# A change to a kernel

A Trainium2 kernel in raw Bass. Each change is traced through the code before it is run; then its result is given, and at the end why.

## The inputs

The reference program's inputs, by name, type and shape:

~~~text
L0_attn_x: float32 [2, 1024, 512]
L0_attn_Wq: float32 [512, 512]
L0_attn_bq: float32 [512]
L0_attn_Bq: float32 [16, 512]
L0_attn_Aq: float32 [512, 16]
L0_attn_Wk: float32 [512, 512]
L0_attn_bk: float32 [512]
L0_attn_Bk: float32 [16, 512]
L0_attn_Ak: float32 [512, 16]
L0_attn_Wv: float32 [512, 512]
L0_attn_bv: float32 [512]
L0_attn_Bv: float32 [16, 512]
L0_attn_Av: float32 [512, 16]
L0_attn_Wo: float32 [512, 512]
L0_attn_bo: float32 [512]
L0_attn_Bo: float32 [16, 512]
L0_attn_Ao: float32 [512, 16]
L0_ffn_Wg: float32 [512, 8]
L0_ffn_W1: float32 [8, 512, 704]
L0_ffn_W3: float32 [8, 512, 704]
L0_ffn_W2: float32 [8, 704, 512]
L0_ffn_sw1: float32 [512, 704]
L0_ffn_sw3: float32 [512, 704]
L0_ffn_sw2: float32 [704, 512]
~~~

## The kernel

This version passes the check below. Parts that the changes do not touch are left out, as marked.

~~~python
from contextlib import ExitStack
import concourse.bass as bass
from concourse import mybir
F32 = mybir.dt.float32
FR = mybir.dt.float32r
BF16 = mybir.dt.bfloat16
U32 = mybir.dt.uint32
ACT = mybir.ActivationFunctionType
ALU = mybir.AluOpType
AX = mybir.AxisListType
P = 128
B, L, D = 2, 1024, 512
T = B * L
NT = T // P
DC = D // P
HEADS = 16
HD = D // HEADS
# ... lines 18 to 24 left out
E = 8
CAP = T // E
F = 704
FC = 6
# ... lines 29 to 32 left out
class Arena:
    def __init__(self, nc, start, end):
        self.nc, self.at, self.end = nc, start, end
    def __call__(self, name, shape, dt):
        size = mybir.dt.size(dt)
        for n in shape[1:]:
            size *= n
        t = self.nc.alloc_sbuf_tensor_at(name, shape, dt, offset=self.at)
        self.at += (size + 31) // 32 * 32
        assert self.at <= self.end, (name, self.at, self.end)
        return t
class Chain:
    def __init__(self, eng, sem, base=0):
        self.eng, self.sem, self.base, self.k = eng, sem, base, 0
# ... lines 47 to 55 left out
def smax_uses(ahead, start=0, stop=HG * HALF // P * 2):
    return [("smax", ahead, hh, qt, n) for hh in range(HG) for qt in range(HALF // P) for n in range(2)][start:stop]
# ... lines 58 to 62 left out
def half_uses(slot, last):
    odd = slot % 2
    plan = [[] for _ in range(KC)]
    if not (last and slot == 3):
# ... lines 67 to 70 left out
    if not (last and slot >= 2):
# ... lines 72 to 77 left out
class Half:
    def __init__(self, g, h, last=False):
        self.g, self.h, self.slot, self.last = g, h, h % 4, last
        self.b, self.hf = self.slot // 2, h % 2
        self.first = isinstance(g, int) and g == 0 and h == 0
        self.plan, self.proj = half_uses(self.slot, last), {} if last else half_proj(self.slot)
        self.uses = [u for kc in self.plan for u in kc]
        self.start = len(PRO_USES) + sum(n_uses(i, last) for i in range(h))
        before = len(PRO_USES) if self.first else n_uses(h + 3, last and h > 0)
        self.before = before
    def halves(self, per, plus=0):
        return self.g * (4 * per) + (self.h * per + plus)
    def units(self, per, plus=0):
        return self.g * (2 * per) + (self.h // 2 * per + plus)
# ... lines 92 to 97 left out
    def projected(self, plus=0):
        return self.units(4, len(PRO_PROJ) + self.h % 2 + plus)
# ... lines 100 to 104 left out
    def after(self, kc, hh):
# ... lines 106 to 109 left out
def n_uses(h, last):
    return sum(len(kc) for kc in half_uses(h % 4, last))
GROUP_USES = sum(n_uses(i, False) for i in range(4))
def all_halves(eng, half, end):
    half(Half(0, 0))
    with eng.Fori(0, NG - 1) as g:
# ... lines 116 to 121 left out
CONV_OWN = {0: ((13, 5), (2, 4)), 1: ((2, 5),)}
FIRST_PROJ = {1: 0, 2: 1, 3: 2}
FIRST = {0: ((13, 3), (2, 0), (2, 1)), 1: ((13, 4), (2, 2)), 2: ((13, 5), (2, 3)), 3: ((2, 4),), 4: ((2, 5),)}
def tail(c):
    return 0 if c < FC - 1 else P - FTAIL
def emit(nc, ctx, x, W, bias, bo, Bm, Am, Wg, W1, W3, W2, sw1, sw3, sw2, out):
    sems = {}
    def sem(name):
        if name not in sems:
            sems[name] = ctx.enter_context(nc.semaphore(name))
        return sems[name]
    bank = [ctx.enter_context(nc.psum_tensor(f"bank{i}", [P, 512], F32))[:] for i in range(8)]
    work, score_bank = bank[0:WORK], bank[WORK:WORK + SCORE]
    pj, ov, dn = bank[5:8]
    wt_d = nc.dram_tensor("wt_d", [4, 2, P, DC, D], F32).ap()
# ... lines 137 to 142 stand in the diff
    v_rows = v_d.rearrange("(t p) d -> p t d", p=P)
    attn_cols = attn_d.rearrange("(c p) t -> p c t", p=P)
    keep = Arena(nc, (nc.sbuf_base + 31) // 32 * 32, nc.sbuf_usable_end)
    xT = [keep(f"xT{s}", [P, DC, T], FR) for s in ("hi", "lo")]
    ident = keep("ident", [P, P], F32)
    ones32 = keep("ones32", [P, HD], F32)
    zeros = keep("zeros", [P, D // 8], F32)
    region = keep.at
    V_BYTES = KC * P * 4
    att = Arena(nc, region, nc.sbuf_usable_end)
    Qs = [att("Qs0", [P, HG, L], FR)]
# ... lines 154 to 159 left out
    mx = [att(f"mx{i}", [P, 16, 2], F32) for i in range(2)]
# ... lines 161 to 170 left out
    stp = Arena(nc, overlay, att.at)
    w_raw = [stp(f"w_raw{i}", [P, DC, D], F32) for i in range(2)]
    xin = [stp(f"xin{i}", [P, D], F32) for i in range(4)]
    w_stage = [[stp(f"w_stage{i}{s}", [P, D], FR) for s in ("hi", "lo")] for i in range(2)]
    wv = [stp(f"wv{s}", [P, DC, D], FR) for s in ("hi", "lo")]
    bv_bc = stp("bv_bc", [P, D], F32)
    v_sb = [stp(f"v_sb{i}", [P, D], F32) for i in range(2)]
    lora_a = stp("lora_a", [P, 4, DC, RANK], F32)
    lora_b = stp("lora_b", [P, D], F32)
    lora_at = stp("lora_at", [P, D], F32)
    early = Arena(nc, region, small_at - V_BYTES)
    wo = [early(f"wo{s}", [P, DC, D], FR) for s in ("hi", "lo")]
    at_in = [early(f"at_in{i}", [P, DC, P], F32) for i in range(4)]
    xr = [early(f"xr{i}", [P, D], F32) for i in range(4)]
    at = [[early(f"at{i}{s}", [P, DC, P], FR) for s in ("hi", "lo")] for i in range(2)]
    bo_bc = early("bo_bc", [P, D], F32)
    early_end = early.at
    w13 = [[early(f"w13_{c}{s}", [P, 2, DC, P], FR) for s in ("hi", "lo")] for c in range(2)]
    wg_raw = early("wg_raw", [P, DC, E], F32)
    st6 = early("st6", [P, 4, 6], F32)
    mv = early("mv", [P, 4, 2], F32)
    ln_v, ln_s, ln_r, ln_t = (early(f"ln_{n}", [P, 4], F32) for n in "vsrt")
# ... lines 193 to 204 stand in the diff
    raw13 = [late(f"raw13_{i}", [P, 2, DC, P], F32) for i in range(2)]
    w13 += [[late(f"w13_{c}{s}", [P, 2, DC, P], FR) for s in ("hi", "lo")] for c in (2, 3)]
    xdi = [late(f"xdi{i}", [P, D], F32) for i in range(2)]
    late_at = late.at
    w13 += [[late(f"w13_{c}{s}", [P, 2 if c < FC - 1 else 1, DC, P], FR) for s in ("hi", "lo")] for c in (4, 5)]
    gate = Arena(nc, late_at, late.at)
    wgp = [gate(f"wgp{s}", [P, DC, P], FR) for s in ("hi", "lo")]
    lgT = gate("lgT", [E, T], F32)
    ffn = Arena(nc, region, early_end)
    w2 = [ffn(f"w2{s}", [P, FC, D], FR) for s in ("hi", "lo")]
    sa = [ffn(f"sa{i}", [P, 512], F32) for i in range(2)]
# ... lines 216 to 223 stand in the diff
    def w_bank(k):
        return bank[(4 if k < 3 * DC else WORK) + k % 2]
    def x1_bank(t):
        return bank[(2, 3)[t % 2]] if t < NT - 4 else bank[(4, 5)[t % 2]]
    def cols(i, j):
        return bass.ds(i * 512 + j * P, P)
    def up_cols(wd, c):
        return wd.rearrange("(c p) h -> p c h", p=P)[:, :, c * P:min((c + 1) * P, F)]
    @block.sync
    def _(sp):
        def value(e):
            return e if isinstance(e, int) else sp.snap(e)
# ... lines 236 to 250 left out
        sp.dma_start(bv_bc[:], bias[2].rearrange("(o d) -> o d", o=1).to_broadcast([P, D])).then_inc(sem("bv_ld"), 16)
# ... lines 252 to 256 left out
        def load_slot(c):
            for m in (1, 0):
                for s in range(2):
                    sp.dma_start(f32(Wsl[:, m, s]), wt_d[m, s][:, :, bass.ds(c, P)]).then_inc(sem("qk"[m] + "_ld"), 16)
                sp.dma_start(bcol[:, m:m + 1],
                             bias[m][bass.ds(c, P)].rearrange("(p o) -> p o", o=1)).then_inc(sem("qk"[m] + "_ld"), 16)
        def load_v(b, c):
            sp.dma_start(V[b][:], v_rows[:, b * KC:(b + 1) * KC, bass.ds(c, P)]).then_inc(sem(f"v_ld{b}"), 16)
# ... lines 265 to 278 left out
        def stack_unit(b, k_need, q_need, v=None):
# ... lines 280 to 283 left out
            if v is not None:
# ... lines 285 to 292 left out
        for i in range(2):
            sp.wait_ge(sem(f"v_st{i}"), 16 * NT // 2)
# ... lines 295 to 299 left out
        def half(v):
            if v.proj and v.slot % 2 == 0:
                stack_unit(1 - v.b, value(v.projected()), value(v.projected(1)), v)
                c, used = value(v.g * P + (v.h // 4 * P + v.b * P)), value(v.halves(KC))
                if not v.first:
                    sp.wait_ge(sem("pv_done"), used)
                load_v(1 - v.b, c)
            elif v.proj and v.slot == 1:
                c, need = value((v.g + 1) * P), value(v.projected())
                sp.wait_ge(sem("pj_done"), need)
                load_slot(c)
            if v.last and v.slot == 2:
                load_wo(v)
            if not v.proj or v.slot % 2:
                next_mrow(v)
            if v.last and v.slot == 1:
# ... lines 316 to 321 stand in the diff
                for t in range(4):
                    load_tile(t)
            if not v.first:
                store(v)
        def load_wo(v):
            sp.wait_ge(sem("st_full"), v.halves(HG * KC))
            for s in range(2):
                sp.dma_start(f32(wo[s][:]), wt_d[3, s]).then_inc(sem("wo_ld"), 16)
            sp.dma_start(bo_bc[:], bo.rearrange("(o d) -> o d", o=1).to_broadcast([P, D])).then_inc(sem("bo_ld"), 16)
            sp.dma_start(wg_raw[:], Wg.rearrange("(c p) e -> p c e", p=P)).then_inc(sem("wg_ld"), 16)
        def load_tile(t):
# ... lines 333 to 338 left out
        def store(v):
# ... lines 340 to 342 left out
            sp.dma_start(attn_d[bass.ds(r, P), b * L + hf * HALF:b * L + (hf + 1) * HALF],
                         attn_sb[hf][:]).then_inc(sem(f"at_st{hf}"), 16)
        all_halves(sp, half, store)
        def load13(wa, wb, c):
            if c < FC - 1:
# ... lines 348 to 354 left out
        def load_set(wa, wb, wc, done, chunks):
            for kind, c in chunks:
                name = "conv13" if kind == 13 else "conv2"
                if not (isinstance(done, int) and done + c < 2):
                    need = value(done + (c - 1))
# ... lines 360 to 372 left out
                load_tile(4 * i + j)
            if i >= 2:
                load_shared((13, i))
        load_shared((13, 4), (2, 2), (13, 5), (2, 3), (2, 4), (2, 5))
        in_set = [kc for c in range(1, FC) for kc in CONV_BEFORE[c]]
        own = [kc for c in (0, 1) for kc in CONV_OWN[c]]
        sp.wait_ge(sem("scat"), 16 * NT)
        for j in range(4):
            sp.dma_start(xdi[j][:], xd_d[j * P:(j + 1) * P, :]).then_inc(sem(f"xd_ld{j}"), 16)
        with sp.Fori(1, 4) as i:
            for j in range(4):
# ... lines 384 to 389 stand in the diff
            ee = value(e)
            w1e, w3e, w2e = (w[bass.ds(ee, 1)].rearrange("o a b -> (o a) b") for w in (W1, W3, W2))
            load_set(w1e, w3e, w2e, e * FC + FC, in_set + own)
        for t in range(NT):
            sp.wait_ge(sem("out_rdy"), t + 1)
            sp.dma_start(out_rows[t * P:(t + 1) * P, :], rows[:, t]).then_inc(sem("out_st"), 16)
        sp.wait_ge(sem("out_st"), 16 * NT)
    @block.gpsimd
    def _(po):
        po.memset(ident[:], 0.0).then_inc(sem("blank"), 1)
        po.memset(ones32[:], 1.0).then_inc(sem("const"), 1)
        po.memset(zeros[:], 0.0).then_inc(sem("zeros"), 1)
        po.wait_ge(sem("blank"), 1)
        po.affine_select(out=ident[:], in_=ident[:], compare_op=ALU.not_equal, fill=1.0, base=0,
                         pattern=[[-1, P]], channel_multiplier=1).then_inc(sem("const"), 1)
        def store_w(n):
            m = W_ORDER[n]
            for dc in range(DC):
                k = (n - 1) * DC + dc
                po.wait_ge(sem("w_lo"), k + DC + 1)
                for s in range(2):
                    po.dma_start(wt_d[m, s][:, dc, :], f32(w_stage[k % 2][s][:])).then_inc(sem(f"w_st{k % 2}_{s}"), 16)
# ... lines 412 to 421 left out
        for i in range(2):
            for s in range(2):
                po.wait_ge(sem(f"w_st{i}_{s}"), 16 * 6)
            po.wait_ge(sem(f"v_st{i}"), 16 * NT // 2)
        po.wait_ge(sem("x_lo"), NT)
        for i in range(2):
            po.memset(f32(Ks[i][96:97, :, :]), 1.0).then_inc(sem("ks_ones"), 1)
        def sums(v, first):
            if not first:
                po.wait_ge(sem("den_done"), v)
            for kc in range(1, SUMS):
                for p in range(2):
# ... lines 434 to 437 left out
                    po.tensor_tensor(psum[:, pr], (prob[0] if kc == 1 else psum)[:, pr], prob[kc % RING][:, pr],
                                     ALU.add).then_inc(sem("sum_done"), 1)
        sums(0, True)
        with po.Fori(1, 4 * NG) as v:
# ... lines 442 to 446 left out
        def residual(i):
            for j in range(4):
                po.wait_ge(sem(f"xr_ld{j}"), i * 16 + 16)
                po.tensor_tensor(xr[j][:], xr[j][:], bo_bc[:], ALU.add).then_inc(sem("xb_rdy"), 1)
# ... lines 451 to 454 left out
        po.memset(allone[:], 1.0).then_inc(sem("rt_const"), 1)
        po.iota(r3["io"][:], pattern=[[0, NT], [1, E]], base=-E, channel_multiplier=0,
                allow_small_or_imprecise_dtypes=True).then_inc(sem("iota"), 1)
        po.wait_ge(sem("blank"), 2)
        po.affine_select(out=tri[:], in_=tri[:], compare_op=ALU.is_ge, fill=0.0, base=0,
                         pattern=[[1, P]], channel_multiplier=-1).then_inc(sem("rt_const"), 1)
        with po.Fori(1, 4) as i:
            residual(i)
        po.wait_ge(sem("xd_zero"), 16)
        po.wait_ge(sem("routed"), 1)
        for t in range(NT):
# ... lines 466 to 483 stand in the diff
            for dc in range(DC):
                for k, (a, b) in enumerate(SPLIT):
                    mm = nc.tensor.matmul(dst, lhs(a, dc), rhs(b, dc), start=dc == 0 and k == 0,
                                          stop=dc == DC - 1 and k == 2)
            return mm
        def turn(dst, src):
            for c in range(DC):
                mm = nc.tensor.transpose(dst[:, c * P:(c + 1) * P], src[:, c * P:(c + 1) * P], ident[:])
            return mm
        pe.sem_inc(sem("used2"), 2)
        pe.wait_ge(sem("const"), 2)
        pe.wait_ge(sem("lora_ld"), 16 * 8)
        for n, m in enumerate(W_ORDER):
            for oc in range(DC):
                mm = nc.tensor.transpose(bank[n][0:RANK, oc * P:(oc + 1) * P], lora_a[:, m, oc, :], ident[:])
            mm.then_inc(sem("a_t"), 1)
        def weights(n, start=0, stop=DC):
# ... lines 501 to 503 left out
            for dc in range(start, stop):
                k = n * DC + dc
# ... lines 506 to 508 left out
                nc.tensor.matmul(dst, lora_b[32 * m:32 * m + RANK, dc * P:(dc + 1) * P],
                                 lora_at[32 * m:32 * m + RANK, :], start=True, stop=False)
                for oc in range(DC):
                    mm = nc.tensor.matmul(dst[:, oc * P:(oc + 1) * P], w_raw[n % 2][:, oc, dc * P:(dc + 1) * P],
                                          ident[:], start=False, stop=oc == DC - 1)
                mm.then_inc(sem("w_mm"), 1)
        def turn_x(i):
            for j in range(4):
# ... lines 517 to 519 left out
                turn(bank[j], xin[j]).then_inc(sem("x_t"), 1)
        def make_v(i):
            pe.wait_ge(sem("w_lo"), DC)
            for t in range(4 * i, 4 * i + 4):
# ... lines 524 to 526 left out
                split3(bank[6 + t % 2], lambda a, dc: xT[a][:, dc, t * P:(t + 1) * P],
                       lambda p, dc: wv[p][:, dc, :]).then_inc(sem("v_mm"), 1)
# ... lines 529 to 539 left out
        def project_unit(m, ph, b, quarters, n, ld_need):
            if 0 in quarters:
                pe.wait_ge(sem("qk"[m] + "_ld"), ld_need)
                if n is not None:
                    pe.wait_ge(sem("pj_done"), n)
            cols = slice(b * L + ph * HALF, b * L + (ph + 1) * HALF)
            for dc in quarters:
                for k, (a, p) in enumerate(SPLIT):
                    mm = nc.tensor.matmul(pj, Wsl[:, m, a, dc, :], xT[p][:, dc, cols], start=dc == 0 and k == 0,
                                          stop=dc == DC - 1 and k == 2)
            if DC - 1 in quarters:
                mm.then_inc(sem("pj_full"), 1)
        def use(j, kind, slot, nm_need):
            dst = work[j % WORK]
            if kind[0] == "smax":
                _, ahead, hh, qt, part = kind
                b, hf = (slot + ahead) % 4 // 2, (slot + ahead) % 2
# ... lines 557 to 563 left out
        pe.wait_ge(sem("x_lo"), NT)
# ... lines 565 to 579 left out
        pe.wait_ge(sem("v_done"), NT)
        def score(v, i):
# ... lines 582 to 584 left out
            elif not v.first:
# ... lines 586 to 590 left out
        def values(v, kc):
            pe.wait_ge(sem("exp_done"), v.halves(HG * KC, HG * (kc + 1)))
            b = v.b if kc >= 0 else (v.slot + 3) % 4 // 2
            if kc == 0:
                pe.wait_ge(sem(f"v_ld{b}"), v.g * 16 + (v.h // 4 * 16 + 16))
                if not v.first:
# ... lines 597 to 601 left out
        def sums(v, parts, first, last):
            for k, part in enumerate(parts):
                for hh in range(HG):
                    mm = nc.tensor.matmul(dn[hh * HD:(hh + 1) * HD, :], ones32[:], part[:, hh, :],
                                          start=first and k == 0, stop=last and k == len(parts) - 1)
# ... lines 607 to 613 left out
        def half(v):
            pe.wait_ge(sem("mrow_ld"), v.halves(64, 64))
            j = 0
            for kc in range(KC):
                for i in range(HG):
                    score(v, HG * kc + i)
                    if i == 2 and (kc or not v.first):
                        values(v, kc - 1)
                    if i == 3 and kc == 0 and not v.first:
                        late_sums(v)
                    if i == 3 and kc == SUMS_AT and not v.first:
# ... lines 625 to 630 left out
                    for kind in v.after(kc, i):
# ... lines 632 to 647 left out
        def project(i):
            for t in range(4 * i, 4 * i + 4):
# ... lines 650 to 652 left out
                split3(bank[(0, 1, 4)[t % 3]], lambda a, dc: at[t % 2][a][:, dc, :],
                       lambda p, dc: wo[p][:, dc, :]).then_inc(sem("o_full"), 1)
        def turn_x1(i):
            for t in range(4 * i, 4 * i + 4):
# ... lines 657 to 659 left out
                turn(x1_bank(t), rows[:, t]).then_inc(sem("x1_t"), 1)
        def logits(i):
# ... lines 662 to 664 left out
            split3(bank[6 + i % 2], lambda a, dc: wgp[a][:, dc, :],
                   lambda p, dc: xT[p][:, dc, i * 512:(i + 1) * 512]).then_inc(sem("lg_full"), 1)
        def up_half(c, half, width, rhs):
            return split3(bank[2 * (c % 2) + half][:, 0:width], lambda a, dc: w13[c][a][:, half, dc, :], rhs)
        def up(c, q, sets, width, rhs):
            pe.wait_ge(sem("conv13"), sets + (c + 1))
            pe.wait_ge(sem("h_done"), q + (c + 1))
            mm = up_half(c, 0, width, rhs)
            if c < FC - 1:
                mm = up_half(c, 1, width, rhs)
            mm.then_inc(sem("ab_full"), 1)
        def down(c, q, sets, width):
            pe.wait_ge(sem("hid_lo"), q + (c + 3))
            pe.wait_ge(sem("conv2"), sets + (c + 1))
            p0 = tail(c)
            for i in range(width // P):
                for k, (a, p) in enumerate(SPLIT):
                    mm = nc.tensor.matmul(bank[4 + i], hid[c % 2][a][p0:P, i * P:(i + 1) * P], w2[p][p0:P, c, :],
                                          start=c == 0 and k == 0, stop=c == FC - 1 and k == 2)
            mm.then_inc(sem("used2"), 1)
        def turn_slots(i):
            pe.wait_ge(sem("h_done"), i * FC + (FC + 2))
            for j in range(4):
                pe.wait_ge(sem(f"xd_ld{j}"), i * 16 + 16)
                turn(bank[j], xdi[j]).then_inc(sem("xd_t"), 1)
        def tokens(i):
            return lambda p, dc: xT[p][:, dc, i * 512:(i + 1) * 512] if isinstance(i, int) else xT[p][:, dc, bass.ds(i * 512, 512)]
        def shared_from(c0, i):
            for c in range(c0, FC):
                if c == 0:
                    pe.wait_ge(sem("xd_lo"), i * 4)
                up(c, i * FC, 0, 512, tokens(i))
                if c == 1:
                    pe.wait_ge(sem("acc_done"), i * 4)
                if c:
                    down(c - 1, i * FC, 0, 512)
            turn_slots(i)
            down(FC - 1, i * FC, 0, 512)
# ... lines 703 to 709 left out
        pe.wait_ge(sem("y_done"), NT)
        up(0, 0, 0, 512, tokens(0))
# ... lines 712 to 714 left out
        pe.wait_ge(sem("x1_lo"), NT)
        up_half(1, 0, 512, tokens(0))
        pe.wait_ge(sem("lg_ev"), 4)
        for t in range(NT):
            mm = nc.tensor.transpose(bank[6][:, t * E:(t + 1) * E], lgT[:, t * P:(t + 1) * P], ident[0:E, 0:E])
# ... lines 720 to 724 left out
        nc.tensor.matmul(bank[7][:, 0:P], tri[:], choices, start=True, stop=True)
        nc.tensor.matmul(bank[7][:, P:2 * P], allone[:], choices, start=True, stop=True).then_inc(sem("rt_mm"), 1)
        up(2, 0, 0, 512, tokens(0))
        pe.wait_ge(sem("pos_rdy"), 1)
        down(0, 0, 0, 512)
        down(1, 0, 0, 512)
        for c in range(3, FC):
            up(c, 0, 0, 512, tokens(0))
            down(c - 1, 0, 0, 512)
        turn_slots(0)
        down(FC - 1, 0, 0, 512)
        with pe.Fori(1, 4) as i:
# ... lines 737 to 752 stand in the diff
        ac.sem_inc(sem("oe_rdy"), 2)
        def turned(i, j, src, full, done):
            ac.wait_ge(sem(full[0]), i * 4 + (j + 1 + full[1]))
            ACTV(xT[0][:, :, cols(i, j)], src.rearrange("p (c n) -> p c n", c=DC), ACT.Identity).then_inc(sem(done), 1)
        for n, m in enumerate(W_ORDER):
            ac.wait_ge(sem("a_t"), n + 1)
            ACTV(lora_at[32 * m:32 * m + RANK, :], bank[n][0:RANK, :], ACT.Copy, scale=LORA).then_inc(sem("a_ev"), 1)
        def weights(n, start=0, stop=DC):
            for dc in range(start, stop):
                k = n * DC + dc
                ac.wait_ge(sem("w_mm"), k + 1)
                if k >= DC + 2:
                    ac.wait_ge(sem(f"w_st{k % 2}_0"), 16 * ((k - DC) // 2))
                ACTV(wv[0][:, dc, :] if n == 0 else w_stage[k % 2][0][:], w_bank(k),
                     ACT.Identity).then_inc(sem("w_hi"), 1)
        def turned_x(i):
            for j in range(4):
                turned(i, j, bank[j], ("x_t", 0), "x_hi")
# ... lines 771 to 777 left out
        def plane_hi(m, ph, n, slot_need, stack_need):
            ac.wait_ge(sem("pj_full"), n)
            ac.wait_ge(sem("qk"[m] + "_ld"), slot_need)
            if stack_need is not None:
                for pair in range(HG // 2):
                    ac.wait_ge(sem(f"{'qk'[m]}_stack_{pair}"), stack_need)
            ACTV(plane[m][0][:, ph * HALF:(ph + 1) * HALF], pj, ACT.Identity,
                 bias=bcol[:, m:m + 1]).then_inc(sem("pl_hi"), 1)
# ... lines 786 to 788 left out
        for i in range(2):
            for s in range(2):
                ac.wait_ge(sem(f"w_st{i}_{s}"), 16 * 6)
            ac.wait_ge(sem(f"v_st{i}"), 16 * NT // 2)
        for n, (m, ph) in enumerate(PRO_PROJ[4:]):
            plane_hi(m, ph, n + 5, 48, 96)
        def half(v):
            for kc in range(KC):
                if kc >= RING or not v.first:
                    ac.wait_ge(sem("pv_done"), v.halves(KC, kc - RING + 1))
                if kc >= RING:
                    ac.wait_ge(sem("sum_done"), v.halves(ADDS, max(2, 2 * (kc - RING))))
                elif not v.first:
                    held = KC - RING + kc
                    if held < SUMS:
                        ac.wait_ge(sem("sum_done"), v.halves(ADDS, 2 * held - ADDS))
                    else:
                        ac.wait_ge(sem("late_done"), v.halves(1))
                for hh in range(HG):
                    i = HG * kc + hh
                    ac.wait_ge(sem("st_full"), v.halves(HG * KC, i + 1))
                    ACTV(prob[kc % RING][:, hh, :], score_bank[i % SCORE], ACT.Exp, scale=SCALE).then_inc(sem("exp_done"), 1)
                    if kc == 0 and hh == HG - 1 and not v.first:
# ... lines 812 to 816 left out
        def take_ov(v):
            hf = 1 - v.hf
            ac.wait_ge(sem("pv_done"), v.halves(KC))
            ac.wait_ge(sem(f"at_st{hf}"), v.g * 32 + (16 * ((v.h - 1) // 2) + 16))
            ACTV(attn_sb[hf][:], ov, ACT.Copy).then_inc(sem("ov_read"), 1)
        def at_hi(t):
            ac.wait_ge(sem(f"at_ld{t % 4}"), t // 4 * 16 + 16)
            if t >= 2:
                ac.wait_ge(sem("o_full"), t - 1)
            ACTV(at[t % 2][0][:], at_in[t % 4][:], ACT.Identity).then_inc(sem("at_hi"), 1)
# ... lines 827 to 830 left out
        all_halves(ac, half, end)
        ac.wait_ge(sem("wgp_zero"), 2)
        ac.wait_ge(sem("wg_ld"), 16)
        ACTV(wgp[0][:, :, 0:E], wg_raw[:], ACT.Identity).then_inc(sem("wgp_hi"), 1)
# ... lines 835 to 837 left out
        def take_logits(i):
            ac.wait_ge(sem("lg_full"), i + 1)
            ACTV(lgT[:, i * 512:(i + 1) * 512], bank[6 + i % 2][0:E, :], ACT.Copy).then_inc(sem("lg_ev"), 1)
        def root(k, name):
            ac.wait_ge(sem(name + "_var"), k)
            ACTV(ln_s[:], ln_v[:], ACT.Sqrt).then_inc(sem(name + "_root"), 1)
        def conv(kind, c, sets, need):
            if kind == 13:
                ac.wait_ge(sem(f"raw13_ld{c % 2}"), sets * 96 + 32 * (c // 2 + 1))
                if need is not None:
                    ac.wait_ge(sem("ab_full"), need + (c + 1))
                ACTV(w13[c][0][:], raw13[c % 2][:, 0:1 + (c < FC - 1)], ACT.Identity).then_inc(sem("conv13_hi"), 1)
            else:
                ac.wait_ge(sem(f"raw2_ld{c % 2}"), sets * 48 + 16 * (c // 2 + 1))
                if need is not None:
                    ac.wait_ge(sem("used2"), need + (c + 3))
                ACTV(w2[0][tail(c):P, c], raw2[c % 2][tail(c):P, :], ACT.Identity).then_inc(sem("conv2_hi"), 1)
        def step(c, q, width):
            r, p0 = c % 2, tail(c)
            ac.wait_ge(sem("ab_full"), q + (c + 1))
            ac.wait_ge(sem("hid_lo"), q + (c + 1))
            ACTV(sa[r][p0:P, 0:width], bank[2 * r][0:P - p0, 0:width], ACT.Silu).then_inc(sem("sa_rdy"), 1)
# ... lines 860 to 868 stand in the diff
                    conv(kind, cc, *ahead)
        def slots_hi(i):
            for j in range(4):
                turned(i, j, bank[j], ("xd_t", 0), "xd_hi")
        for i in range(4):
            for t in range(4 * i + 2, min(4 * i + 6, NT)):
                at_hi(t)
            if i >= 2:
                take_logits(i - 2)
            if i:
                x1_hi(i - 1)
# ... lines 880 to 886 left out
        ac.wait_ge(sem("rt_d"), 1)
        ACTV(r3["ex"][:], r3["d"][:], ACT.Exp).then_inc(sem("rt_ex"), 1)
        ac.wait_ge(sem("xd_zero"), 16)
        for c in range(FC):
            if c:
                step(c, 0, 512)
            for kind, cc in FIRST.get(c, ()):
                conv(kind, cc, 0, None)
        slots_hi(0)
        with ac.Fori(1, 3) as i:
            steps(i * FC, 512, None, None)
# ... lines 898 to 916 stand in the diff
        ve.sem_inc(sem("at_done"), 1)
        ve.sem_inc(sem("h_done"), 2)
        ve.sem_inc(sem("hid_lo"), 2)
        for i in range(2):
            ve.sem_inc(sem(f"at_st{i}"), 16)
        def turned(i, j, src, hi, lo):
            ve.wait_ge(sem(hi), i * 4 + (j + 1))
            TT(xT[1][:, :, cols(i, j)], src.rearrange("p (c n) -> p c n", c=DC), f32(xT[0][:, :, cols(i, j)]),
               ALU.subtract).then_inc(sem(lo), 1)
        def weights(n, start=0, stop=DC):
            for dc in range(start, stop):
                k = n * DC + dc
                hi, lo = (wv[s][:, dc, :] if n == 0 else w_stage[k % 2][s][:] for s in range(2))
# ... lines 930 to 932 left out
                TT(lo, w_bank(k), f32(hi), ALU.subtract).then_inc(sem("w_lo"), 1)
        def turned_x(i):
            for j in range(4):
                turned(i, j, bank[j], "x_hi", "x_lo")
        def make_v(i):
            for t in range(4 * i, 4 * i + 4):
# ... lines 939 to 941 left out
                TT(v_sb[t % 2][:], bank[6 + t % 2], bv_bc[:], ALU.add).then_inc(sem("v_done"), 1)
# ... lines 943 to 953 left out
        def plane_lo(m, ph, n):
            part = slice(ph * HALF, (ph + 1) * HALF)
            ve.wait_ge(sem("pl_hi"), n)
            nc.vector.scalar_tensor_tensor(out=plane[m][1][:, part], in0=pj, scalar=bcol[:, m:m + 1],
                                           in1=f32(plane[m][0][:, part]), op0=ALU.add,
                                           op1=ALU.subtract).then_inc(sem("pj_done"), 1)
        def use(kind, j, n, hf, stack_need):
            src = work[j % WORK]
            ve.wait_ge(sem("wk_full"), n)
            if kind[0] == "smax":
                _, ahead, hh, qt, part = kind
                ins = RED(mx[(hf + ahead) % 2][:, 4 * hh + qt, part:part + 1], src, AX.X, ALU.max)
            else:
                if stack_need is not None:
# ... lines 968 to 970 left out
            if kind == LAST_SMAX:
                ve.wait_ge(sem("wk_done"), n)
                RED(nm[:], mx[1 - hf][:], AX.X, ALU.max, negate=True).then_inc(sem("nm_rdy"), 1)
# ... lines 974 to 981 left out
        def half(v):
            j = 0
            for kc, uses in enumerate(v.plan):
# ... lines 985 to 990 left out
                if 3 <= kc < 7 and not v.first:
# ... lines 992 to 999 left out
        def norm_out(v):
# ... lines 1001 to 1003 left out
            TT(attn_sb[hf][:], attn_sb[hf][:], rden[:], ALU.mult).then_inc(sem("at_done"), 1)
        def at_rest(t):
            ve.wait_ge(sem("at_hi"), t + 1)
            TT(at[t % 2][1][:], at_in[t % 4][:], f32(at[t % 2][0][:]), ALU.subtract).then_inc(sem("at_lo"), 1)
        def end(v):
            at_rest(0)
            at_rest(1)
            invert(v, 0, 4)
            norm_out(v)
        all_halves(ve, half, end)
        ve.wait_ge(sem("wgp_hi"), 1)
        TT(wgp[1][:, :, 0:E], wg_raw[:], f32(wgp[0][:, :, 0:E]), ALU.subtract).then_inc(sem("wgp_lo"), 1)
        def row(t):
            return rows[:, bass.ds(t, 1), :].rearrange("p o d -> p (o d)")
        def variances(link, name):
            for j in range(4):
# ... lines 1020 to 1032 stand in the diff
                ve.wait_ge(sem("o_full"), t + 1)
                ve.wait_ge(sem("xb_rdy"), t + 1)
                TT(rows[:, t], bank[(0, 1, 4)[t % 3]], xr[j][:], ALU.add).then_inc(sem("y_done"), 1)
                if t + 2 < NT:
                    at_rest(t + 2)
                ve.wait_ge(sem("y_done"), t + 1)
                link(nc.vector.bn_stats(st6[:, j], rows[:, t]))
        def x1_rest(i):
            for j in range(4):
                turned(i, j, x1_bank(4 * i + j), "x1_hi", "x1_lo")
        def conv(kind, c, sets):
            if kind == 13:
                ve.wait_ge(sem("conv13_hi"), sets * FC + (c + 1))
                TT(w13[c][1][:], raw13[c % 2][:, 0:1 + (c < FC - 1)], f32(w13[c][0][:]), ALU.subtract).then_inc(sem("conv13"), 1)
            else:
                ve.wait_ge(sem("conv2_hi"), sets * FC + (c + 1))
                p0 = tail(c)
                TT(w2[1][p0:P, c], raw2[c % 2][p0:P, :], f32(w2[0][p0:P, c]), ALU.subtract).then_inc(sem("conv2"), 1)
        def step(c, q, width):
            r, p0 = c % 2, tail(c)
            gated = bank[2 * r + 1] if c < FC - 1 else bank[2 * r]
            ve.wait_ge(sem("sa_rdy"), q + (c + 1))
            TT(sa[r][p0:P, 0:width], gated[p0:P, 0:width], sa[r][p0:P, 0:width], ALU.mult).then_inc(sem("h_done"), 1)
            ve.wait_ge(sem("hid_hi"), q + (c + 1))
            TT(hid[r][1][p0:P, 0:width], sa[r][p0:P, 0:width], f32(hid[r][0][p0:P, 0:width]),
               ALU.subtract).then_inc(sem("hid_lo"), 1)
        link = Chain(ve, sem("ln1_chain"))
        for i in range(4):
            tiles(i, link)
            variances(link, "ln1")
            if i:
                x1_rest(i - 1)
            scales(link, i + 1, "ln1")
            for j in range(4):
                t = 4 * i + j
                TS(rows[:, t], rows[:, t], mv[:, j, 0:1], ln_r[:, j:j + 1], ALU.subtract, ALU.mult).then_inc(sem("x1_rdy"), 1)
# ... lines 1069 to 1072 left out
        def over_e(t):
            return t[:].unsqueeze(2).to_broadcast([P, NT, E])
        def by_t(b, k=0):
            return b[:, k * P:(k + 1) * P].rearrange("p (t e) -> p t e", e=E)
        link = Chain(ve, sem("rt_chain"))
        ve.wait_ge(sem("rt_mm"), 1)
        nc.vector.tensor_copy(r3["lg"][:], by_t(bank[6])).then_inc(sem("lg_read"), 1)
        ve.wait_ge(sem("lg_read"), 1)
        link(RED(r2["mx"][:], r3["lg"][:], AX.X, ALU.max))
        TT(r3["d"][:], r3["lg"][:], over_e(r2["mx"]), ALU.subtract).then_inc(sem("rt_d"), 1)
        ve.wait_ge(sem("rt_d"), 1)
        ve.wait_ge(sem("iota"), 1)
        link(nc.vector.scalar_tensor_tensor(out=r3["c"][:], in0=r3["d"][:], scalar=0.0, in1=r3["io"][:],
                                            op0=ALU.is_equal, op1=ALU.mult))
        link(RED(r2["em"][:], r3["c"][:], AX.X, ALU.min))
        link(TT(r3["oh"][:], r3["io"][:], over_e(r2["em"]), ALU.is_equal))
        nc.vector.tensor_copy(oh_bf[:], r3["oh"][:]).then_inc(sem("oh_rdy"), 1)
        ve.wait_ge(sem("rt_ex"), 1)
        link(RED(r2["sm"][:], r3["ex"][:], AX.X, ALU.add))
        link(nc.vector.reciprocal(r2["gate"][:], r2["sm"][:]))
        ve.wait_ge(sem("rt_mm"), 2)
        link(nc.vector.memset(r3["s0"][:, 0:1, :], 0.0))
        link(nc.vector.tensor_copy(r3["s0"][:, 1:NT, :], by_t(bank[7], 1)[:, 0:NT - 1, :]))
        a, b = "s0", "s1"
        for k in (1, 2, 4, 8):
            nc.vector.tensor_copy(r3[b][:, 0:k, :], r3[a][:, 0:k, :])
            link(TT(r3[b][:, k:NT, :], r3[a][:, k:NT, :], r3[a][:, 0:NT - k, :], ALU.add))
            a, b = b, a
        TT(r3["c"][:], by_t(bank[7]), r3[a][:], ALU.add).then_inc(sem("pos_rdy"), 1)
        ve.wait_ge(sem("pos_rdy"), 1)
        link(TT(r3["c"][:], r3["c"][:], r3["oh"][:], ALU.mult))
        link(RED(r2["ps"][:], r3["c"][:], AX.X, ALU.add))
        link(TS(r2["keep"][:], r2["ps"][:], float(CAP), None, ALU.is_le))
        link(nc.vector.scalar_tensor_tensor(out=r2["flat"][:], in0=r2["em"][:], scalar=float(CAP), in1=r2["ps"][:],
                                            op0=ALU.mult, op1=ALU.add))
# ... lines 1108 to 1116 stand in the diff
                for kind, cc in CONV_OWN.get(c, ()) if own is not None else ():
                    conv(kind, cc, own)
                for kind, cc in CONV_BEFORE.get(c, ()) if ahead is not None else ():
                    conv(kind, cc, ahead)
        def slots_lo(i):
            for j in range(4):
                turned(i, j, bank[j], "xd_hi", "xd_lo")
        def add_shared(i):
            ve.wait_ge(sem("used2"), i * FC + (FC + 2))
            for j in range(4):
                TT(row(i * 4 + j), bank[4 + j], row(i * 4 + j), ALU.add).then_inc(sem("acc_done"), 1)
        for c in range(FC):
# ... lines 1129 to 1134 left out
        with ve.Fori(1, 3) as i:
            steps(i * FC, 512, None, None)
            slots_lo(i)
            add_shared(i)
        steps(3 * FC, 512, None, 1)
        slots_lo(3)
        add_shared(3)
        with ve.Fori(0, E - 1) as e:
            steps(e * FC + 4 * FC, CAP, e + 1, e + 2)
        steps((E + 3) * FC, CAP, E, None)
        link = Chain(ve, sem("ln2_chain"))
# ... lines 1146 to 1161 stand in the diff
def build(nc, args):
    by_name = dict(zip(_INS + ["out"], args))
    per = {k: [by_name[f"L0_attn_{k}{m}"] for m in "qkvo"] for k in "WbBA"}
    ff = [by_name[f"L0_ffn_{n}"] for n in ("Wg", "W1", "W3", "W2", "sw1", "sw3", "sw2")]
    with ExitStack() as ctx:
        emit(nc, ctx, by_name["L0_attn_x"], per["W"], per["b"][:3], per["b"][3], per["B"], per["A"], *ff, by_name["out"])
def kernel(**inputs):
    import numpy as _np
    import concourse.bacc as _bacc
    from concourse import mybir as _mybir
    from concourse.bass_utils import run_bass_kernel_spmd as _run
    nc = _bacc.Bacc("TRN2", target_bir_lowering=False, num_devices=1)
    arrays, args = {}, []
    for name in _INS:
        a = _np.ascontiguousarray(inputs[name])
        arrays[f"in_{name}_dram"] = a
        args.append(nc.dram_tensor(f"in_{name}_dram", a.shape, _mybir.dt.from_np(a.dtype), kind="ExternalInput").ap())
    for i, (shape, dtype) in enumerate(_OUTS):
        dt = _mybir.dt.from_np(_np.dtype(dtype))
        args.append(nc.dram_tensor(f"out_{i}_dram", shape, dt, kind="ExternalOutput").ap())
# ... lines 1182 to 1184 left out
~~~

## The check

Each version is built for the chip and then run in the instruction-level simulator with its race detector on. The run must end, and the outputs must be finite and agree with the reference within bounds. A version can fail by a data race, a semaphore race, a deadlock, NaN or inf, wrong values, a read of memory that it has not written, or a refusal by the build. The simulator fills memory that was never written with NaN and refuses most reads of bytes that still belong to an earlier tile.

## Change 1, to the kernel above

~~~diff
--- before.py
+++ after.py
@@ -137,6 +137,7 @@
     v_d = nc.dram_tensor("v_d", [T, D], F32).ap()
     attn_d = nc.dram_tensor("attn_d", [D, T], F32).ap()
     xd_d = nc.dram_tensor("xd_d", [E * CAP, D], F32).ap()
+    gate_d = nc.dram_tensor("gate_d", [E * CAP, 1], F32).ap()
     oe_d = nc.dram_tensor("oe_d", [E * CAP, D], F32).ap()
     x_rows = x.rearrange("b l d -> (b l) d")
     out_rows = out.rearrange("b l d -> (b l) d")
@@ -193,12 +194,14 @@
     mid = Arena(nc, small_at - V_BYTES, overlay)
     raw2 = [mid(f"raw2_{i}", [P, D], F32) for i in range(2)]
     r3 = {n: mid(f"r3_{n}", [P, NT, E], F32) for n in ("lg", "d", "ex", "c", "oh", "s0", "s1", "io")}
-    r2 = {n: mid(f"r2_{n}", [P, NT], F32) for n in ("mx", "sm", "gate", "em", "ps", "keep", "flat", "t", "u", "gk")}
+    r2 = {n: mid(f"r2_{n}", [P, NT], F32) for n in ("mx", "sm", "gate", "em", "ps", "keep", "flat", "t", "u")}
+    ln_rb = [[mid(f"ln_{n}{i}", [P, 4], F32) for n in ("scale", "shift")] for i in range(2)]
     tri = mid("tri", [P, P], BF16)
     allone = mid("allone", [P, P], BF16)
     oh_bf = mid("oh_bf", [P, NT, E], BF16)
     sidx = mid("sidx", [P, NT], U32)
-    gidx = mid("gidx", [P, NT], U32)
+    lidx = mid("lidx", [P, NT], U32)
+    gate_sb = mid("gate_sb", [P, E * CAP // P], F32)
     wide = Arena(nc, overlay, sum_at)
     rows = wide("rows", [P, NT, D], F32)
     late = Arena(nc, sum_at, nc.sbuf_usable_end)
@@ -216,8 +219,6 @@
     hid = [[ffn(f"hid{i}{s}", [P, 512], FR) for s in ("hi", "lo")] for i in range(2)]
     oe_sb = [ffn(f"oe_sb{i}", [P, D], F32) for i in range(2)]
     xdi += oe_sb
-    cmb = Arena(nc, region, early_end)
-    got = [cmb(f"got{i}", [P, D], F32) for i in range(8)]
     block = ctx.enter_context(nc.Block())
     def f32(ap):
         return ap.bitcast(F32)
@@ -316,6 +317,7 @@
                 sp.wait_ge(sem("zeros"), 1)
                 sp.dma_start(xd_d.rearrange("(p n) (a b) -> p (n a) b", p=P, a=8),
                              zeros[:].unsqueeze(1).to_broadcast([P, E * CAP // P * 8, D // 8])).then_inc(sem("xd_zero"), 16)
+                sp.dma_start(gate_d.rearrange("(p n) o -> p (n o)", p=P), zeros[:, 0:E * CAP // P]).then_inc(sem("gate_zero"), 16)
             if v.last and v.slot == 3:
                 for hf in range(2):
                     sp.wait_ge(sem(f"at_st{hf}"), 16 * 2 * NG)
@@ -384,6 +386,8 @@
                 r, need = value(i * 4 * P + j * P), value(i * 4 + (j - 3))
                 sp.wait_ge(sem("xd_t"), need)
                 sp.dma_start(xdi[j][:], xd_d[bass.ds(r, P), :]).then_inc(sem(f"xd_ld{j}"), 16)
+        sp.wait_ge(sem("gate_put"), 16 * NT)
+        sp.dma_start(gate_sb[:], gate_d.rearrange("(n p) o -> p (n o)", p=P)).then_inc(sem("gate_ld"), 16)
         load_set(W1[0], W3[0], W2[0], FC, in_set)
         load_set(W1[0], W3[0], W2[0], FC, own)
         with sp.Fori(1, E) as e:
@@ -466,18 +470,33 @@
             po.indirect_dma_start(out=xd_d, out_offset=bass.IndirectOffsetOnAxis(ap=sidx[:, t:t + 1], axis=0),
                                   in_=rows[:, t, :], in_offset=None, bounds_check=E * CAP - 1,
                                   oob_is_err=False).then_inc(sem("scat"), 16)
-        with po.Fori(0, E) as e:
+        po.wait_ge(sem("gate_zero"), 16)
+        for t in range(NT):
+            po.indirect_dma_start(out=gate_d, out_offset=bass.IndirectOffsetOnAxis(ap=sidx[:, t:t + 1], axis=0),
+                                  in_=r2["gate"][:, t:t + 1], in_offset=None, bounds_check=E * CAP - 1,
+                                  oob_is_err=False).then_inc(sem("gate_put"), 16)
+        def store_oe(e):
             for i in range(2):
                 po.wait_ge(sem("oe_rdy"), e * 2 + (i + 3))
                 po.dma_start(oe_d[bass.ds(e * CAP + i * P, P), :], oe_sb[i][:]).then_inc(sem(f"oe_st{i}"), 16)
+        with po.Fori(0, E - 1) as e:
+            store_oe(e)
+        def add_rows(t, idx, experts, done):
+            po.indirect_dma_start(out=rows[:, t, :], out_offset=None, in_=oe_d,
+                                  in_offset=bass.IndirectOffsetOnAxis(ap=idx[:, t:t + 1], axis=0),
+                                  bounds_check=experts * CAP - 1, oob_is_err=False,
+                                  compute_op=ALU.add).then_inc(sem(done), 16)
+        po.wait_ge(sem("acc_done"), NT)
+        for i in range(2):
+            po.wait_ge(sem(f"oe_st{i}"), 16 * (E - 1))
+        for t in range(NT):
+            add_rows(t, sidx, E - 1, "most_added")
+        store_oe(E - 1)
+        po.wait_ge(sem("most_added"), 16 * NT)
         for i in range(2):
             po.wait_ge(sem(f"oe_st{i}"), 16 * E)
         for t in range(NT):
-            if t >= 8:
-                po.wait_ge(sem("z_done"), t - 7)
-            po.indirect_dma_start(out=got[t % 8][:], out_offset=None, in_=oe_d,
-                                  in_offset=bass.IndirectOffsetOnAxis(ap=gidx[:, t:t + 1], axis=0),
-                                  bounds_check=E * CAP - 1, oob_is_err=False).then_inc(sem(f"gath{t % 8}"), 16)
+            add_rows(t, lidx, E, f"all_added{t}")
     @block.tensor
     def _(pe):
         def split3(dst, lhs, rhs):
@@ -737,16 +756,23 @@
             shared_from(0, i)
         pe.wait_ge(sem("xd_lo"), NT)
         pe.wait_ge(sem("acc_done"), NT)
-        with pe.Fori(0, E) as e:
-            slots = lambda p, dc: xT[p][:, dc, bass.ds(e * CAP, CAP)]
+        def up_slots(c, e, plus=0):
+            up(c, e * FC + (4 + plus) * FC, e * FC + (1 + plus) * FC, CAP,
+               lambda p, dc: xT[p][:, dc, bass.ds(e * CAP + plus * CAP, CAP)])
+        def expert(e, last=False):
             q, sets = e * FC + 4 * FC, e * FC + FC
-            for c in range(FC):
-                up(c, q, sets, CAP, slots)
+            for c in range(1, FC):
+                up_slots(c, e)
                 if c == 1:
                     pe.wait_ge(sem("oe_rdy"), e * 2 + 2)
-                if c:
-                    down(c - 1, q, sets, CAP)
+                down(c - 1, q, sets, CAP)
+            if not last:
+                up_slots(0, e, 1)
             down(FC - 1, q, sets, CAP)
+        up_slots(0, 0)
+        with pe.Fori(0, E - 1) as e:
+            expert(e)
+        expert(E - 1, last=True)
     @block.scalar
     def _(ac):
         ACTV = nc.scalar.activation
@@ -860,9 +886,11 @@
             ac.wait_ge(sem("h_done"), q + (c + 3))
             ac.wait_ge(sem("used2"), q + (c + 1))
             ACTV(hid[r][0][p0:P, 0:width], sa[r][p0:P, 0:width], ACT.Identity).then_inc(sem("hid_hi"), 1)
-        def steps(q, width, own, ahead):
+        def steps(q, width, own, ahead, between=None):
             for c in range(FC):
                 step(c, q, width)
+                if c == 0 and between is not None:
+                    take_oe(between)
                 for kind, cc in CONV_OWN.get(c, ()) if own else ():
                     conv(kind, cc, *own)
                 for kind, cc in CONV_BEFORE.get(c, ()) if ahead else ():
@@ -898,19 +926,30 @@
             slots_hi(i)
         steps(3 * FC, 512, None, (1, 3 * FC))
         slots_hi(3)
+        def take_oe(after):
+            ac.wait_ge(sem("used2"), after * FC + (4 * FC + 2))
+            for i in range(2):
+                if not (isinstance(after, int) and after == 1):
+                    ac.wait_ge(sem(f"oe_st{i}"), after * 16 - 16)
+                ACTV(oe_sb[i][:], bank[4 + i], ACT.Copy,
+                     scale=gate_sb[:, bass.ds(after * 2 - 2 + i, 1)]).then_inc(sem("oe_rdy"), 1)
         def expert(e, first=False, last=False):
-            steps(e * FC + 4 * FC, CAP, (e + 1, e * FC + 3 * FC), None if last else (e + 2, e * FC + 4 * FC))
-            ac.wait_ge(sem("used2"), e * FC + (5 * FC + 2))
-            for i in range(2):
-                if not first:
-                    ac.wait_ge(sem(f"oe_st{i}"), e * 16)
-                ACTV(oe_sb[i][:], bank[4 + i], ACT.Copy).then_inc(sem("oe_rdy"), 1)
+            steps(e * FC + 4 * FC, CAP, (e + 1, e * FC + 3 * FC), None if last else (e + 2, e * FC + 4 * FC),
+                  None if first else e)
+        ac.wait_ge(sem("gate_ld"), 16)
         expert(0, first=True)
-        with ac.Fori(1, E - 1) as e:
+        expert(1)
+        with ac.Fori(2, E - 1) as e:
             expert(e)
         expert(E - 1, last=True)
+        take_oe(E)
         for k in range(4):
             root(k + 1, "ln2")
+            ac.wait_ge(sem("ln2_shift"), k + 1)
+            for j in range(4):
+                t, (scale, shift) = 4 * k + j, ln_rb[k % 2]
+                ACTV(rows[:, t], rows[:, t], ACT.Identity, scale=scale[:, j:j + 1],
+                     bias=shift[:, j:j + 1]).then_inc(sem("out_rdy"), 1)
     @block.vector
     def _(ve):
         TT, TS, RED = nc.vector.tensor_tensor, nc.vector.tensor_scalar, nc.vector.tensor_reduce
@@ -1020,13 +1059,13 @@
                 ins = nc.vector.bn_aggr(mv[:, j], st6[:, j])
             link(ins)
             TS(ln_v[:], mv[:, :, 1], EPS, None, ALU.add).then_inc(sem(name + "_var"), 1)
-        def scales(link, k, name):
+        def scales(link, k, name, out=ln_r):
             ve.wait_ge(sem(name + "_root"), k)
             link(nc.vector.reciprocal(ln_r[:], ln_s[:]))
             link(TT(ln_t[:], ln_r[:], ln_r[:], ALU.mult))
             link(TT(ln_t[:], ln_t[:], ln_v[:], ALU.mult))
             link(TS(ln_t[:], ln_t[:], -0.5, 1.5, ALU.mult, ALU.add))
-            link(TT(ln_r[:], ln_r[:], ln_t[:], ALU.mult))
+            link(TT(out[:], ln_r[:], ln_t[:], ALU.mult))
         def tiles(i, link):
             for j in range(4):
                 t = 4 * i + j
@@ -1108,9 +1147,9 @@
         link(TS(r2["t"][:], r2["keep"][:], -2.0 * E * CAP, 3.0 * E * CAP - 1.0, ALU.mult, ALU.add))
         link(TT(r2["t"][:], r2["t"][:], r2["flat"][:], ALU.add))
         link(nc.vector.tensor_copy(sidx[:], r2["t"][:]))
-        link(TS(r2["u"][:], r2["t"][:], E * CAP - 1.0, None, ALU.min))
-        link(nc.vector.tensor_copy(gidx[:], r2["u"][:]))
-        TT(r2["gk"][:], r2["gate"][:], r2["keep"][:], ALU.mult).then_inc(sem("routed"), 1)
+        link(TS(r2["u"][:], r2["t"][:], (E - 1.0) * CAP, 2.0 * E * CAP, ALU.is_lt, ALU.mult))
+        link(TT(r2["u"][:], r2["u"][:], r2["t"][:], ALU.add))
+        nc.vector.tensor_copy(lidx[:], r2["u"][:]).then_inc(sem("routed"), 1)
         def steps(q, width, own, ahead):
             for c in range(FC):
                 step(c, q, width)
@@ -1146,16 +1185,17 @@
         for k in range(4):
             for j in range(4):
                 t = 4 * k + j
-                ve.wait_ge(sem(f"gath{t % 8}"), 16 * (t // 8 + 1))
-                nc.vector.scalar_tensor_tensor(out=rows[:, t], in0=got[t % 8][:], scalar=r2["gk"][:, t:t + 1],
-                                               in1=rows[:, t], op0=ALU.mult, op1=ALU.add).then_inc(sem("z_done"), 1)
-                ve.wait_ge(sem("z_done"), t + 1)
+                ve.wait_ge(sem(f"all_added{t}"), 16)
                 link(nc.vector.bn_stats(st6[:, j], rows[:, t]))
             variances(link, "ln2")
-            scales(link, k + 1, "ln2")
-            for j in range(4):
-                t = 4 * k + j
-                TS(rows[:, t], rows[:, t], mv[:, j, 0:1], ln_r[:, j:j + 1], ALU.subtract, ALU.mult).then_inc(sem("out_rdy"), 1)
+            scale, shift = ln_rb[k % 2]
+            if k >= 2:
+                ve.wait_ge(sem("out_rdy"), 4 * (k - 1))
+            scales(link, k + 1, "ln2", scale)
+            nc.vector.scalar_tensor_tensor(out=shift[:], in0=mv[:, :, 0], scalar=-1.0, in1=scale[:], op0=ALU.mult,
+                                           op1=ALU.mult).then_inc(sem("ln2_shift"), 1)
+            if k < 3:
+                ve.wait_ge(sem("ln2_shift"), k + 1)
 _INS = ["L0_attn_x"] + [f"L0_attn_{k}{m}" for m in "qkvo" for k in "WbBA"] + [
     "L0_ffn_Wg", "L0_ffn_W1", "L0_ffn_W3", "L0_ffn_W2", "L0_ffn_sw1", "L0_ffn_sw3", "L0_ffn_sw2"]
 _OUTS = [((B, L, D), "float32")]
~~~

### Trace

1. Hunks in order.
 - DRAM gains gate_d [2048,1].
 - Arena mid drops gk and gidx; it gains ln_rb (4 × [P,4]), lidx and gate_sb [P,16]. The eight got tiles are gone.
 - sync: zero gate_d (gate_zero), then later load gate_sb (gate_ld) after gate_put.
 - gpsimd: gate scatters (gate_put); store_oe split into 7 looped + 1; two accumulating gather passes into rows (most_added, all_added0..15).
 - tensor: up(0) of the next expert issued before down(5) of the current one.
 - scalar: take_oe moved after step 0 of the next expert, scaled by gate_sb; final normalisation of rows (ln2_shift, out_rdy).
 - vector: scales gets out; lidx replaces gidx; ln2 loop writes scale and shift.

2. Indices. E*CAP = 2048, CAP = 256. io runs from -8, so flat = -2048 + 256e + ps. For a kept token t = 2047 + flat = 256e + ps - 1, range 0..2047. For a dropped one t = 6143 + flat, at least 4096. Do the two passes add each token exactly once? lidx adds 4096 when t < 1792. Pass one uses sidx with bound 1791, so experts 0..6 are added. Pass two uses lidx with bound 2047, so only 1792..2047 is in bounds. A dropped token is out of bounds in both. All values are small enough to be exact in fp32.

3. Gate values. `r2["gate"]` is written under link before routed, and gpsimd waits `routed` >= 1 and `gate_zero` >= 16. Kept slots are unique, so no index repeats among valid ones. Unfilled slots hold 0 from `zeros[:, 0:16]`, which fits zeros [P,64]. The sync load waits 16*NT, the full total, and "(n p)" puts slot n*128+p at gate_sb[p,n]. Expert 3, half 1 begins at row 896, n = 7; take_oe(4) with i=1 reads column 4*2-2+1 = 7. The first is 0, the last 15. scalar waits gate_ld before expert(0). The size-1 o in the rearrangement leaves one stride-128 dimension, which is slow but addresses the intended words.

4. Does the new wait on gate_put close a cycle? sync has already issued all xdi loads before it. gpsimd needs only gate_zero, issued in the half of slot 1 of the last group, and routed. Neither depends on an expert weight load, so it closes.

5. Tensor early up. up(0) for expert e+1 waits `h_done >= e*FC+5*FC+1`. With the initial 2, e=0 needs 31, meaning 29 steps: step 4 of expert 0 has been multiplied. That step was the last reader of banks 0 and 1; step 5 reads bank 2. conv13 must reach 13 at e=0: chunk 0 of set 2, converted in expert 0's ahead work. CONV_BEFORE's contents are left out, yet the load line `in_set` covers c = 1..5, and the own part holds only (13,5), (2,4), (2,5). Ahead conversions therefore concern 13:0..4 and 2:0..3. Their needs are ab_full of this expert's ups and used2 up to down(3), all issued before the early up. None waits for down(5).

6. Scalar side at expert 1. Step 0 needs ab_full 31, given by the early up, and used2 >= 31, i.e. 29 downs, through down(4) of expert 0. hid[0] was last read by down(4), while down(5) reads hid[1]. take_oe(1) waits used2 >= 32, exactly 30 downs. Then tensor at expert 1: up(1) into banks 2,3, wait oe_rdy >= 4, down(0) into banks 4,5. oe_rdy starts at 2 and take_oe(1) makes it 4, so bank 4 is not overwritten while read. Could tensor and scalar block each other? down(5) of expert 0 needs hid_lo 32 and conv2 12, from step 5 and from own (2,5) at c=1 of expert 0, all earlier in scalar and vector order. Middle trip e=4: take_oe(4) waits used2 50 = 48+2. Last: take_oe(8) waits 74 = 72+2.

7. oe_sb reuse. take_oe(2) waits oe_st 16, the store of expert 0; take_oe(8) waits 112, seven stores. store_oe(e) waits oe_rdy 2e+3+i, and take_oe(e+1) supplies it. The gpsimd loop ends at e=6, whose value comes from take_oe(7) inside the last expert, before take_oe(8). No circular wait remains.

8. Accumulating DMAs. They are issued from gpsimd; the Trainium skill's DMA page says accumulate is for SWDGE, and that another accumulate on the same bytes must wait for the earlier one's semaphore. acc_done >= NT precedes the first pass, so the vector adds are complete. The second pass waits most_added 256, the full sum of sixteen. Within a pass each DMA has its own rows[:, t]. The xd scatters that read rows were complete before sync could load xdi, and through that chain before acc_done reached NT.

9. store_oe(7) is issued before most_added is awaited. Is there an overlap in oe_d? It writes 1792..2047; pass one is bounded at 1791, and valid reads stay below. Its source operand names all of oe_d, so a coarse tracker could object; actual bytes are disjoint. Pass two waits both oe_st at 128.

10. Final norm. bn_stats waits all_added{t}. Each group chains variance, root and reciprocal, the last write going to scale; shift = -mean*scale, and scalar computes rows*scale+shift. For k=2, ln_rb[0] is rewritten only after out_rdy 4, four activations of k=0. For k=3 the wait is 8. mv is read by the shift op, and the next group waits ln2_shift k+1 before overwriting it. ln_s is rewritten only after the next var, behind the chained reciprocal. The scalar writes to rows come after the chained bn_stats reads. sync stores on out_rdy t+1.

11. Space and legality. mid: minus 128 bytes, plus 128 for ln_rb, 64 for lidx, 64 for gate_sb: growth 128 bytes; the total cannot be formed. Semaphore names grow by about a dozen; the limit cannot be checked from the printed lines. The [P,1] fp32 scale and bias operands are legal on ScalarE. The register-held offset for scale is the one unusual operand; the Trainium skill does not say it is refused.

12. Weighing. Values, semaphore counts and bank reuse all close. The riskiest new access is store_oe(7) beside pass one, closed by `bounds_check=experts * CAP - 1`. Residual doubt lies in how strictly oe_d is tracked and in the dynamic scale operand. The forecast is a pass.

Verdict before the run: it passes the check (chance of passing: 80 in 100).

### Result

The version was refused by the build.

~~~text
ValueError: Your last dimension for gate_d ap.ap=[[1, 128], [128, 16]] isn't contiguous! This results in O(n) DMAs for 1 element each. Fix or silence with `dma_start(..., allow_slow_non_contiguous=True)` or `with nc.allow_non_contiguous_dma(reason=...)`, which add [1, 1] padding
  line 1222, in kernel: build(nc, args)
  line 1207, in build: emit(nc, ctx, by_name["L0_attn_x"], per["W"], per["b"][:3], per["b"][3], per["B"], per["A"], *ff, by_name["out"])
  line 233, in emit: @block.sync
  line 390, in _: sp.dma_start(gate_sb[:], gate_d.rearrange("(n p) o -> p (n o)", p=P)).then_inc(sem("gate_ld"), 16)
~~~

## Trying a fix

Step 3 of the trace saw the stride-128 dimension but called it merely slow; the build refuses it. `gate_d` is [2048, 1], and `"(n p) o -> p (n o)"` merges n with the size-1 o. The message prints the source: [1, 128] is p with step 1, and [128, 16] is n, now last, with step 128. The added load of `gate_sb` set this off. Short of the opt-in that the message offers, the repair has to supply a unit-step last dimension while keeping slot n*128+p at `gate_sb[p, n]`, since `take_oe` reads whole half-expert columns. A `"(p n)"` load would be contiguous but would permute the gates. One load per column gives [1, 128], [1, 1], the shape in which `bcol` is loaded. Sixteen completions then require a wait of 256 on `gate_ld`. The zeroing of `gate_d` uses `"(p n)"` and ends in a unit step already.

~~~diff
--- before.py
+++ after.py
@@ -388,5 +388,6 @@
                 sp.dma_start(xdi[j][:], xd_d[bass.ds(r, P), :]).then_inc(sem(f"xd_ld{j}"), 16)
         sp.wait_ge(sem("gate_put"), 16 * NT)
-        sp.dma_start(gate_sb[:], gate_d.rearrange("(n p) o -> p (n o)", p=P)).then_inc(sem("gate_ld"), 16)
+        for n in range(E * CAP // P):
+            sp.dma_start(gate_sb[:, n:n + 1], gate_d[n * P:(n + 1) * P, :]).then_inc(sem("gate_ld"), 16)
         load_set(W1[0], W3[0], W2[0], FC, in_set)
         load_set(W1[0], W3[0], W2[0], FC, own)
@@ -937,5 +938,5 @@
             steps(e * FC + 4 * FC, CAP, (e + 1, e * FC + 3 * FC), None if last else (e + 2, e * FC + 4 * FC),
                   None if first else e)
-        ac.wait_ge(sem("gate_ld"), 16)
+        ac.wait_ge(sem("gate_ld"), 16 * (E * CAP // P))
         expert(0, first=True)
         expert(1)
~~~

Each source is 128 consecutive words with a unit last dimension, as in the `bcol` load, so the refusal goes. The sixteen columns are disjoint, and the wait for 256 is their full total, so no partial count can pass. The new count is the only new risk from the patch. The refusal came before the gpsimd, scalar and vector blocks were built, so a fault there may still show: the accumulating gathers beside the last `oe_d` store, or the register-held scale column. Chance of passing: 66 in 100.

The patched version passed the check.

The run confirms that the sixteen loads build and that the gates and the wait for 256 are right in the simulator; the patched version was not run on a chip. The patch mainly quiets the check: 2048 one-word elements still move, now in patterns that end in a size-1 dimension. It gives up the single load and adds fifteen DMAs and their count. The printed lines show no second place to mend.

## Why change 1 failed

The rule is the builder's, as its message puts it for this raw Bass kernel: a DMA pattern must not end in a strided dimension unless the code opts in, by an argument of the call or a `with` around it. The Trainium skill's DMA page gives the cost behind it, one descriptor per element. Before the change no gate passed through DRAM: the vector engine read each token's gate from `r2["gk"]` in SBUF as a [P, 1] scalar. The change reordered the gates by slot, which put consecutive words of `gate_d` on different partitions.

On a chip. The build refuses this version, so no program exists and nothing reaches a chip.

The trace in hindsight. Step 3 went wrong. It found the pattern and passed over it: "slow but addresses the intended words". It assumed that slow is legal and asked only whether the values land correctly. The other plain DMA on `gate_d`, the zeroing by `"(p n) o -> p (n o)"`, gives [[16, 128], [1, 16]], which ends in a unit step; setting the two side by side shows the difference. Step 11 considered the legality of the activation operands but not that of the DMA patterns.

The two doubts that step 12 kept did not decide the case. The patched version passed with the `oe_d` source of step 9 and the register-held scale column of step 11 unchanged. Step 5 inferred which conversions run ahead from `in_set` and `CONV_OWN`, while the contents of `CONV_BEFORE` are not printed; the pass bears its conclusion out but does not show those lines.

A repair that removes the one-word reads would load `gate_d` with slots along the free dimension, 16 partitions of 128 words, and transpose the result on chip. That is a larger patch, and it was not run.

To carry over. When a change adds a DMA on a rearranged DRAM tensor, write out its [step, count] pairs and look at the last one. If its step is above 1 in raw Bass, as here, the builder refuses the DMA unless the code opts in, even when every address is right. Then count the elements that each descriptor moves: a pattern that ends in [1, 1] can build, as in the patch, and still move one word at a time.
